# A change to a kernel

A Trainium2 kernel in Tile. Each change is traced through the code before it is run; then its result is given, and at the end why.

## The inputs

From the reference program:

~~~python
kernel_name = 'mk_recurrent_d1_jaxref_r8_4b7ec9'
def setup_inputs(seed: int=0):
    np.random.seed(seed)
    _w = jnp.asarray
    def _L0_attn_setup():
        import jax, jax.numpy as jnp
        import numpy as np
        import math
        B, L, D, H = (32, 64, 512, 32)
        HD = D // H
        key = jax.random.key(seed)
        ks = jax.random.split(key, 9)
        s = 1.0 / math.sqrt(D)
        return {'x': jax.random.normal(ks[0], (B, L, D), jnp.float32), 'Wq': jax.random.normal(ks[1], (D, D), jnp.float32) * s, 'bq': jax.random.normal(ks[2], (D,), jnp.float32) * s, 'Wk': jax.random.normal(ks[3], (D, D), jnp.float32) * s, 'bk': jax.random.normal(ks[4], (D,), jnp.float32) * s, 'Wv': jax.random.normal(ks[5], (D, D), jnp.float32) * s, 'bv': jax.random.normal(ks[6], (D,), jnp.float32) * s, 'Wo': jax.random.normal(ks[7], (D, D), jnp.float32) * s, 'bo': jax.random.normal(ks[8], (D,), jnp.float32) * s}
    _L0_attn_in = _L0_attn_setup()
    def _L0_ffn_setup():
        import jax, jax.numpy as jnp
        import numpy as np
        BATCH, TOK, DIM, OUT = (4, 256, 512, 512)
        E, R, TOP_K = (8, 16, 2)
        SCALING = 16.0 / R
        key = jax.random.key(seed)
        ks = jax.random.split(key, 6)
        return {'x': jax.random.normal(ks[0], (BATCH, TOK, DIM), dtype=jnp.float32), 'W_base': jax.random.normal(ks[1], (OUT, DIM), dtype=jnp.float32) / np.sqrt(DIM), 'b_base': jax.random.normal(ks[2], (OUT,), dtype=jnp.float32) * 0.01, 'W_gate': jax.random.normal(ks[3], (E, DIM), dtype=jnp.float32) * 0.01, 'A': jax.random.normal(ks[4], (E, R, DIM), dtype=jnp.float32) / np.sqrt(DIM), 'B': jax.random.normal(ks[5], (OUT, OUT // OUT * R * 0 + R), dtype=jnp.float32)[None].repeat(E, 0) * 0.0 + jax.random.normal(ks[5], (E, OUT, R), dtype=jnp.float32) * 0.02}
    _L0_ffn_in = _L0_ffn_setup()
    _d = {'L0_attn_x': _L0_attn_in['x'], 'L0_attn_Wq': _L0_attn_in['Wq'], 'L0_attn_bq': _L0_attn_in['bq'], 'L0_attn_Wk': _L0_attn_in['Wk'], 'L0_attn_bk': _L0_attn_in['bk'], 'L0_attn_Wv': _L0_attn_in['Wv'], 'L0_attn_bv': _L0_attn_in['bv'], 'L0_attn_Wo': _L0_attn_in['Wo'], 'L0_attn_bo': _L0_attn_in['bo'], 'L0_ffn_W_base': _L0_ffn_in['W_base'], 'L0_ffn_b_base': _L0_ffn_in['b_base'], 'L0_ffn_W_gate': _L0_ffn_in['W_gate'], 'L0_ffn_A': _L0_ffn_in['A'], 'L0_ffn_B': _L0_ffn_in['B']}
    _x0 = _d['L0_attn_x']
    _d['L0_attn_x'] = jax.random.normal(jax.random.fold_in(jax.random.key(seed), 1), (2, 1024, 512), dtype=_x0.dtype)
    del _x0
    return _d
~~~

## The kernel

This version passes the check below. Parts that the changes do not touch are left out, as marked.

~~~python
from contextlib import ExitStack
import concourse.bass as bass
import concourse.tile as tile
from concourse import mybir
from concourse.masks import make_identity
from concourse._compat import with_exitstack
F32 = mybir.dt.float32
BF16 = mybir.dt.bfloat16
I32 = mybir.dt.int32
AF = mybir.ActivationFunctionType
ALU = mybir.AluOpType
AX = mybir.AxisListType
PSUM = bass.MemoryType.PSUM
ENGINES = {getattr(mybir.EngineType, e) for e in ("PE", "DVE", "Activation", "Pool", "SP")}
P = 128
D = 512
H = 32
HD = 16
HP = 32
VS = HD + 1
VW = H * VS + HP - VS
NG = H // 4
KC = D // P
E = 8
R = 16
ER = E * R
# ... lines 27 to 42 left out
def direct(ctx, tc, sound, x, wq, wk, wv, wo, wb, wa, wg, wB, bq, bk, bv, bo, bb, out):
    nc = tc.nc
    NB, L, _ = x.shape
    C = 512
    NC = L // C
    TT = C // P
    ctx.enter_context(tc.manual_schedule(engines=ENGINES))
    cst = ctx.enter_context(tc.tile_pool(name="cst", bufs=1))
    sb = ctx.enter_context(tc.tile_pool(name="sb", bufs=2))
    small = ctx.enter_context(tc.tile_pool(name="small", bufs=3))
    ps_s = ctx.enter_context(tc.tile_pool(name="ps_s", bufs=2, space=PSUM))
# ... lines 54 to 63 stand in the diff
    first = [x_first[:, t] for t in range(TT)]
    for t in range(TT):
        nc.sync.dma_start(out=first[t], in_=x[0, t * P : (t + 1) * P, :])
    def load_w(src, cols, name, o0=0):
        t = cst.tile([P, KC, cols], F32, name=name)
        nc.sync.dma_start(
# ... lines 70 to 75 stand in the diff
        return t
    b_rows = cst.tile([2 * KC, P], F32, name="b_rows")
    nc.scalar.dma_start(out=b_rows[0:KC], in_=bq.rearrange("(kc p) -> kc p", p=P))
# ... lines 79 to 94 stand in the diff
            return w.rearrange("(kc p) o -> p kc o", p=P)
# ... lines 96 to 105 stand in the diff
    ident = cst.tile([P, P], F32, name="ident")
    make_identity(nc, ident)
    warm = ps_mm.tile([P, D], F32, tag="mm", name="warm")
    for n in range(4 * WARM):
        nc.tensor.matmul(
            warm[:, n % 4 * P : n % 4 * P + P], lhsT=ident, rhs=ident, start=True, stop=True
        )
    b_sb = cst.tile([P, 2 * KC], F32, name="b_sb")
    bq_sb, bk_sb = b_sb[:, 0:KC], b_sb[:, KC : 2 * KC]
    mhalf = cst.tile([P, 1], F32, name="mhalf")
    nc.gpsimd.memset(mhalf, -0.5)
    half = cst.tile([P, 2], F32, name="half")
    for par in range(2):
        nc.vector.tensor_reduce(
            half[:, par : par + 1],
            ident.rearrange("p (s a d) -> p a s d", a=2, d=HD)[:, par],
            AX.XY,
            ALU.add,
        )
    causal = cst.tile([P, P], F32, name="causal")
# ... lines 126 to 130 left out
    rev = cst.tile([P, E], F32, name="rev")
    nc.gpsimd.iota(
        rev, pattern=[[-1, E]], base=E, channel_multiplier=0,
        allow_small_or_imprecise_dtypes=True,
    )
    ones = cst.tile([P, 1], F32, name="ones")
# ... lines 137 to 140 left out
    MM = 0.853
    TR = 0.11
    WAIT = object()
    turned_at, now = {}, [0]
    xns, xnTs, kTs, qTs, vs, gs, oTs = {}, {}, {}, {}, {}, {}, {}
    def mm_tile(name):
        return ps_mm.tile([P, D], F32, tag="mm", name=name)
    def matmul(o, lhsT, rhs, start, stop):
        for j in range(0, P, 32):
            nc.tensor.matmul(
                o[j : j + 32],
                lhsT=lhsT[:, j : j + 32] if len(lhsT.shape) == 2 else lhsT[:, j // 32],
                rhs=rhs,
                start=start,
                stop=stop,
            )
# ... lines 157 to 159 left out
        for t, xt in enumerate(xs):
# ... lines 161 to 170 left out
        for t, xt in enumerate(xs):
# ... lines 172 to 174 left out
    SQ = 32
    NS = P // SQ
    def layernorm_task(b, c):
        xt = chunk_tile(b, c)
# ... lines 179 to 186 left out
        tiles = [xt[:, t] for t in range(TT)]
        for _ in range(3 if b else 2):
            yield WAIT
        s0 = statistics(tiles[0:2])
# ... lines 191 to 197 left out
        xnT = sb.tile([P, KC, C], F32, tag="xnT", bufs=3, name=f"xnT_{b}_{c}")
# ... lines 199 to 223 left out
        xnTs[b, c] = xnT
        turned_at[b, c] = now[0]
    def first_task():
        xnT = sb.tile([P, KC, C], F32, tag="xnT", bufs=3, name="xnT_0_0")
        qT = sb.tile([P, 2, C], F32, tag="qT", bufs=3, name="qT_0_0_0")
        kT = sb.tile([P, C], F32, tag="kT", bufs=4, name="kT_0_0_0")
        xnTs[0, 0], qTs[0, 0, 0], kTs[0, 0, 0] = xnT, qT, kT
# ... lines 231 to 258 left out
        s0 = statistics(first[0:1])
# ... lines 260 to 284 left out
    def qk_task(b, oc, c):
        xnT = xnTs[b, c]
        qk_begun.append((b, oc, c))
        pq = mm_tile("pq")
        for k in range(KC):
            matmul(
                pq, lhsT=wq_sb[oc][:, k, :], rhs=xnT[:, k, :], start=k == 0, stop=k == KC - 1
            )
            if k < KC - 1:
                yield MM
        qT = sb.tile([P, 2, C], F32, tag="qT", bufs=3, name=f"qT_{b}_{oc}_{c}")
        for par in range(2):
            nc.vector.tensor_scalar(
                qT[:, par], pq, bq_sb[:, oc : oc + 1], half[:, par : par + 1], ALU.add, ALU.mult
            )
        qTs[b, oc, c] = qT
        yield MM
        pk = mm_tile("pk")
        for k in range(KC):
            matmul(
                pk, lhsT=wk_sb[oc][:, k, :], rhs=xnT[:, k, :], start=k == 0, stop=k == KC - 1
            )
            if k < KC - 1:
                yield MM
        kT = sb.tile([P, C], F32, tag="kT", bufs=4, name=f"kT_{b}_{oc}_{c}")
        nc.vector.tensor_scalar(kT, pk, bk_sb[:, oc : oc + 1], None, ALU.add)
        kTs[b, oc, c] = kT
        yield MM
    def project(ps, b, i, w, stop=True):
        xnT, t = xnTs[b, i // TT], i % TT
        for k in range(KC):
            matmul(
                ps,
                lhsT=xnT[:, k, t * P : (t + 1) * P],
                rhs=w[:, k, :],
                start=k == 0,
                stop=stop and k == KC - 1,
# ... lines 322 to 342 stand in the diff
        def each(name):
            return small.tile([P, TT], F32, tag=name, bufs=1, name=name)
        def every(name):
            return small.tile([P, TT, E], F32, tag=name, bufs=1, name=name)
        def over(t):
            return t.unsqueeze(2).to_broadcast([P, TT, E])
        mx = each("mx")
        nc.vector.tensor_reduce(mx, lg, AX.X, ALU.max)
        pr = every("pr")
        nc.vector.tensor_tensor(pr, lg, over(mx), ALU.subtract)
        yield WAIT
        nc.scalar.activation(pr, pr, AF.Exp)
        def top(p, n):
# ... lines 356 to 359 left out
            nc.vector.tensor_tensor(
                key, key, rev.unsqueeze(1).to_broadcast([P, TT, E]), ALU.mult
# ... lines 362 to 365 left out
            nc.vector.tensor_tensor(key, key, over(m), ALU.mult)
            return m, key
        m1, r1 = top(pr, 1)
        yield WAIT
        nc.vector.tensor_tensor(pr, pr, r1, ALU.subtract)
# ... lines 371 to 377 left out
        nc.vector.tensor_tensor(
            hw.rearrange("p t (e r) -> p t e r", e=E),
            hl[:, :, 0:ER].rearrange("p t (e r) -> p t e r", e=E),
            r1.unsqueeze(3).to_broadcast([P, TT, E, R]),
            ALU.mult,
# ... lines 383 to 388 left out
        hwT = sb.tile([P, NS, TT, SQ], F32, tag="hwT", bufs=2, name="hwT")
        scr = dram.tile([NS, SQ, NS, TT * SQ], F32, tag="hscr", name="hscr")
# ... lines 391 to 393 left out
        def place():
            for q in range(NS):
                nc.sync.dma_start(
                    out=hwT[q * SQ : (q + 1) * SQ].rearrange("d i t r -> d i (t r)"),
                    in_=scr[:, :, q].rearrange("i d m -> d i m"),
                )
        later.append((now[0] + 1, place))
        hwTs[b, c] = hwT
        turned_at[b, c, "h"] = now[0]
    hls, hwTs, projected_at = {}, {}, {}
    qk_begun = [(0, 0, 0)]
    def route_task(b, c):
        hl = sb.tile([P, TT, ER + E], F32, tag="hl", bufs=1, name="hl")
        for t in range(TT):
            ph = mm_tile("ph")[:, 0 : ER + E]
            for _ in project(ph, b, c * TT + t, wag_sb):
                yield MM * (ER + E) / D
            nc.scalar.copy(hl[:, t], ph)
# ... lines 412 to 433 stand in the diff
        return oTs[b, c]
    def post(n, b, oc, c, avs):
        o = outputs(b, c)[:, oc]
        u = (b * KC + oc) * NC + c
        if u > (units[-1][0] * KC + units[-1][1]) * NC + units[-1][2]:
            u -= 1
        den = dram.tile([2, 4, HD, W], F32, tag="den", name="den")
        back = dram.tile([2, 4, C], F32, tag="back", name="back")
        for par, t in enumerate((o, avs)):
            nc.sync.dma_start(
                out=den[par].rearrange("s j w -> s (j w)"), in_=t[HD - par :: HP]
# ... lines 445 to 447 left out
        def merge():
# ... lines 449 to 453 left out
            nc.gpsimd.tensor_scalar(avs, avs, half[:, 1:2], None, ALU.mult)
        def collect():
            nc.vector.scalar_tensor_tensor(o, o, half[:, 0:1], avs, ALU.mult, ALU.add)
            for par in range(2):
                nc.sync.dma_start(out=avs[HD - par :: HP], in_=back[par])
        def finish():
            rb = sb.tile([P, C], F32, tag="rb", bufs=1, name="rb")
            nc.vector.stream_shuffle(rb, avs, [HD] * HD + [HD - 1] * HD)
            nc.vector.tensor_tensor(o, o, rb, ALU.mult)
            posts.setdefault((b, c), []).append(n + 6 + wait)
        wait = 0 if (b, oc, c) == units[-2] else 1
        later.append((n + 2, spread))
        later.append((n + 3 + wait, merge))
        later.append((n + 4 + wait, collect))
        later.append((n + 6 + wait, finish))
    def post_tile(b, oc, c, t, pars, avs):
        pt2 = mm_tile("pt_o")[:, 0 : 2 * P].rearrange("p (a s r) -> p a s r", a=2, s=4)
# ... lines 471 to 474 left out
        if not last_out:
            last_out.append(sb.tile([P, TT, P], F32, tag="hw", bufs=1, name="olast"))
        rc = rc_last[:, :, t]
        heads = last_out[0][:, t].rearrange("p (s a d) -> p a s d", s=4, a=2)
        for a in pars:
            nc.vector.reciprocal(rc[:, a], pt2[:, a, :, HD - a])
            nc.vector.tensor_tensor(
                heads[:, a],
                pt2[:, a, :, HD * a : HD * a + HD],
                rc[:, a].unsqueeze(2).to_broadcast([P, 4, HD]),
                ALU.mult,
            )
            posted.append(t)
    posts, posted, later, last_out = {}, [], [], []
# ... lines 489 to 525 stand in the diff
        y = sb.tile([P, D], F32, tag="tmp", name="y")
        nc.vector.tensor_tensor(y, po, gs.pop((b, i)), ALU.mult)
        nc.vector.tensor_tensor(y, y, bases[t], ALU.add)
        nc.sync.dma_start(out=out[b, i * P : (i + 1) * P, :], in_=y)
    def whole_task(b, c, t, hold=0):
        turned = []
        yield lambda: turn_last(b, c, t, turned), TR
        while not turned or normalized(b, c) < KC - 1:
            yield WAIT
        y, g = sb.tile([P, D], F32, tag="tmp", name="y"), gs[b, c * TT + t]
        nc.gpsimd.tensor_tensor(y, bo_sb, g, ALU.mult)
        nc.gpsimd.tensor_tensor(bases[t], bases[t], y, ALU.add)
        while now[0] < hold:
            yield WAIT
        po = mm_tile("po")
        for _ in project_out(po, b, c, t, 0, KC):
            yield MM
        finish_tile(b, c, t, po)
        yield MM
    def most_task(b, c, t):
        po = mm_tile("po")
        for _ in project_out(po, b, c, t, 0, KC - 1):
            yield MM
        y, g = sb.tile([P, D], F32, tag="tmp", name="y"), gs[b, c * TT + t]
        nc.vector.tensor_add(y, po, bo_sb)
        nc.gpsimd.tensor_tensor(y, y, g, ALU.mult)
        nc.gpsimd.tensor_tensor(bases[t], bases[t], y, ALU.add)
        yield MM
    def rest_task(b, c, t):
        turned = []
        last_in_range()
        yield lambda: turn_last(b, c, t, turned), TR
        while not turned:
# ... lines 559 to 565 stand in the diff
        nc.tensor.matmul(pn, lhsT=ones, rhs=fine, start=True, stop=True)
        finish_tile(b, c, t, po)
        count = small.tile([1, 1], F32, tag="count", bufs=1, name="count")
        nc.vector.tensor_reduce(count, pn, AX.X, ALU.add)
        nc.vector.tensor_copy(sound, count)
        yield MM
    def in_range(ok, flat, low, high):
        nc.vector.tensor_scalar(ok, flat, high, None, ALU.is_le)
        nc.vector.scalar_tensor_tensor(ok, flat, low, ok, ALU.is_ge, ALU.mult)
# ... lines 575 to 579 left out
    def test_task():
        n = (NB * KC * NC - 1) * W
        ok = sb.tile([P, D], F32, tag="tmp", name="ok")[:, 0:n]
# ... lines 583 to 585 left out
    def unit_steps(c):
        k0 = c * TT
        steps = []
        for par in range(2):
            steps += [[(par, kt, 0, C, 0)] for kt in range(k0 + 1)]
            steps.append([(par, k0 + 1, P, C - P, 0), (par, k0 + 3, C - P, P, C - P)])
        if not c:
            steps[1], steps[2] = steps[2], steps[1]
        steps.append([(par, k0 + 2, 2 * P, 2 * P, 2 * P * par) for par in range(2)])
        return steps
    def last_steps(c):
        k0 = c * TT
        pieces = []
        for t in range(TT):
            for par in range(2):
                for kt in [k0 + t] + list(range(k0 + t)):
                    pieces.append((par, kt, t * P, P, len(pieces) % 4 * P))
        return [pieces[n : n + 4] for n in range(0, len(pieces), 4)]
    units = [(b, oc, c) for b in range(NB) for oc in range(KC) for c in range(NC)]
    units[-3], units[-2] = units[-2], units[-3]
    for n in (1, 2 * KC + 1):
        units[n], units[n + 1] = units[n + 1], units[n]
    plan, starts = [], {}
    for u in units:
# ... lines 610 to 616 stand in the diff
            self.due, self.steps, self.cost, self.after = due, steps, cost, after
            self.takes, self.frees, self.uses = dict(takes), dict(frees), uses
            self.ready = ready or (lambda: True)
            self.begun = self.waiting = False
            for u in uses:
                users[u] = users.get(u, 0) + 1
            tasks.append(self)
        def released(self, n):
            return not self.waiting if self.begun else (
                self.after <= n
                and self.ready()
                and all(room[t] >= k for t, k in self.takes.items())
            )
        def step(self):
            if not self.begun:
                self.begun = True
                for t, k in self.takes.items():
                    room[t] -= k
            try:
                return next(self.steps)
            except StopIteration:
                tasks.remove(self)
                for t, k in self.frees.items():
                    room[t] += k
                for u in self.uses:
                    users[u] -= 1
                    if not users[u]:
                        room[u[0]] += 1
# ... lines 645 to 650 stand in the diff
            s0 = starts[b, 0, c]
            xn = [("xnT", b, c)]
            if not b and not c:
                room["x"] -= 1
                Task(1, first_task(), 8 * MM, takes={"xnT": 1, "qT": 1, "kT": 1}, uses=xn)
            else:
                Task(
                    s0 - 4, layernorm_task(b, c), 0.0, after=s0 - (40 if c == 0 else 30) if b else -9,
                    takes={"x": 1, "xnT": 1}, frees={"x": 1},
                )
            turned_ = lambda u=(b, c): now[0] > turned_at.get(u, now[0]) + 3
            for oc in range(KC):
                if oc or b or c:
                    Task(
                        starts[b, oc, c] - 1, qk_task(b, oc, c), 8 * MM, takes={"qT": 1, "kT": 1},
                        uses=xn,
# ... lines 667 to 675 stand in the diff
                ready=turned_,
            )
            Task(
# ... lines 679 to 699 stand in the diff
                )
                for t in range(TT - 1):
                    last_but_one = t == TT - 2
                    Task(
                        len(plan) + 9 if last_but_one else len(plan) - 1,
                        whole_task(b, c, t, len(plan) - 1 if last_but_one else 0),
                        4 * MM + TR, after=before, ready=lambda t=t: posted.count(t) == 2,
                    )
                Task(
                    len(plan), most_task(b, c, TT - 1), 3 * MM, after=before,
                    ready=lambda b=b, c=c: normalized(b, c) == KC - 1,
                )
                Task(
                    len(plan) + 1, rest_task(b, c, TT - 1), MM + TR, after=before,
                    ready=lambda: posted.count(TT - 1) == 2,
                )
    tasks.sort(key=lambda x: x.due)
    total = sum(x.cost for x in tasks)
    last_work = 16 * MM + 4 * TR
    spent = 0.0
    late, active = [], []
    def turn_late():
        late.sort(key=lambda x: x[0])
        late.pop(0)[1]()
        for x in tasks:
            x.waiting = False
    def fill(n):
        nonlocal spent
        now[0] = n
        within = 0 <= n < len(plan)
        for x in tasks:
            x.waiting = False
        begin = starts[units[-1]] + 2
        even = (total - spent) / max(1, len(plan) - n)
        if n == len(plan) - 1:
            even = 2 * MM
        share = spent + (min(even, (total - last_work - spent) / (begin - n)) if n < begin else even)
        while True:
            free = [x for x in tasks if x.cost and x.released(n)]
            if not free or free[0].due > n + 1:
                due = [x.steps.__name__ for x in tasks if x.cost and x.due <= n + 1]
                if due:
                    assert late, (n, due)
                    turn_late()
                    continue
                if not free or spent + MM / 2 >= share:
                    break
            task = active[0] if active else free[0]
            active[:] = [task]
            cost = task.step()
            if cost is None or cost is WAIT:
                task.waiting = True
                active.clear()
            elif isinstance(cost, tuple):
                late.append((n, cost[0]))
                spent += cost[1]
            else:
                spent += cost
        for x in [x for x in later if x[0] <= n]:
            later.remove(x)
            x[1]()
        for x in [x for x in tasks if not x.cost and x.released(n)]:
# ... lines 762 to 767 stand in the diff
    avs_now, avs_last = {}, {}
    def scores(n):
        (b, oc, c), pieces, _, _ = plan[n]
        ss = [ps_s.tile([P, 2, C], F32, tag="s", name=f"s{p}") for p in range(2)]
        for m, (par, kt, q0, w, col) in enumerate(pieces):
            kT = kTs[b, oc, kt // TT]
            for s in range(4):
                rows = slice(32 * s, 32 * s + 32)
                nc.tensor.matmul(
                    ss[s // 2][:, s % 2, col : col + w],
                    lhsT=kT[rows, kt % TT * P : kt % TT * P + P],
                    rhs=qTs[b, oc, c][rows, par, q0 : q0 + w],
# ... lines 780 to 782 left out
        pt = sb.tile([P, 4, C], F32, tag="pt", name="pt")
        for pair in range(2):
            nc.scalar.activation(pt[:, 2 * pair : 2 * pair + 2], ss[pair], AF.Exp, scale=0.25)
        return pt
    def masked(n, pt):
        (b, oc, c), pieces, _, _ = plan[n]
        cols = [col for _, kt, q0, _, col in pieces if kt * P == c * C + q0]
        if cols:
            gap = cols[-1] - cols[0]
            for pair in range(2):
                hs = slice(2 * pair, 2 * pair + 2)
                if gap == C // 2:
                    d = pt[:, hs].rearrange("p h (m q) -> p h m q", m=2)[:, :, :, 0:P]
                    mask = causal.unsqueeze(1).unsqueeze(1).to_broadcast([P, 2, 2, P])
# ... lines 797 to 803 left out
    def values(n, pt):
# ... lines 805 to 807 left out
        for par, kt, q0, w, col in pieces:
# ... lines 809 to 815 left out
            for s in range(4):
                h = 8 * oc + 2 * s + par
                nc.tensor.matmul(
                    avs_now[par][32 * s : 32 * s + 32, q0 : q0 + w],
                    lhsT=vs[b, kt][:, h * VS - HD * par : h * VS - HD * par + HP],
# ... lines 821 to 824 left out
        if (b, oc, c) == units[-1]:
            for par, kt, q0, _, _ in pieces:
                t = q0 // P
                if kt * P != c * C + q0 - P or not (par or t == TT - 1):
                    continue
                pars = [par] if t == TT - 1 else [0, 1]
                if t not in avs_last:
                    avs_last[t] = sb.tile([P, C], F32, tag="avs", name="avs")
# ... lines 833 to 835 left out
                late.append((n + 2, lambda a=(b, oc, c, t, pars, avs): post_tile(*a)))
        elif is_last:
            nc.vector.tensor_copy(outputs(b, c)[:, oc], avs_now[0])
            avs = sb.tile([P, C], F32, tag="avs", name="avs")
            nc.vector.tensor_copy(avs, avs_now[1])
            post(n, b, oc, c, avs)
    fill(-2)
    pts = {}
    for n, ((b, oc, c), _, _, is_last) in enumerate(plan):
        pts[n] = scores(n)
        if is_last:
            room["qT"] += 1
            room["kT"] += 2 if c == NC - 1 else 0
# ... lines 849 to 855 stand in the diff
    values(last, pts.pop(last))
    third = next(x for x in tasks if x.begun)
    third.step()
    turn_late()
    while late or tasks:
        fill(last + 99)
def general(
    ctx,
# ... lines 864 to 867 left out
    wv: bass.AP,
    wo: bass.AP,
    wb: bass.AP,
# ... lines 871 to 879 left out
):
    nc = tc.nc
    NB, L, _ = x.shape
    NCH = L // 256
    cst = ctx.enter_context(tc.tile_pool(name="cst", bufs=1))
    sb = ctx.enter_context(tc.tile_pool(name="sb", bufs=2))
    small = ctx.enter_context(tc.tile_pool(name="small", bufs=3))
    ps_s = ctx.enter_context(tc.tile_pool(name="ps_s", bufs=2, space=PSUM))
    ps_mm = ctx.enter_context(tc.tile_pool(name="ps_mm", bufs=2, space=PSUM))
    ps_tr = ctx.enter_context(tc.tile_pool(name="ps_tr", bufs=1, space=PSUM))
    ps_av = ctx.enter_context(tc.tile_pool(name="ps_av", bufs=1, space=PSUM))
    def load_x(b, i):
        xt = sb.tile([P, D], F32, tag="x", bufs=5, name=f"x_{b}_{i}")
        nc.sync.dma_start(out=xt, in_=x[b, i * P : (i + 1) * P, :])
        return xt
    xs = {(0, 0): load_x(0, 0), (0, 1): load_x(0, 1)}
    def load_w(src, cols, name, eng):
        t = cst.tile([P, KC, cols], F32, name=name)
        eng.dma_start(out=t, in_=src.rearrange("(kc p) o -> p kc o", p=P))
        return t
# ... lines 900 to 910 left out
    wv_sb = load_w(wv, D, "wv_sb", nc.sync)
    bv_sb = load_b(bv, "bv_sb")
    wb_sb = load_w(wb, D, "wb_sb", nc.scalar)
    wB_sb = cst.tile([P, D], F32, name="wB_sb")
    nc.sync.dma_start(out=wB_sb, in_=wB)
    bb_sb = load_b(bb, "bb_sb")
    wo_sb = load_w(wo, D, "wo_sb", nc.sync)
    bo_sb = load_b(bo, "bo_sb")
# ... lines 919 to 950 left out
    def layernorm_T(b, i):
        xt = xs[b, i]
# ... lines 953 to 960 left out
        xn = sb.tile([P, D], F32, tag="xn", bufs=1, name="xn")
# ... lines 962 to 965 left out
        xnT = sb.tile([P, KC, P], F32, tag="xnT", name="xnT")
        nc.scalar.copy(xnT.rearrange("p k t -> p (k t)"), pt)
        return xnT
    def project(ps, xnT, w, stop=True):
        for k in range(KC):
            nc.tensor.matmul(
                ps, lhsT=xnT[:, k, :], rhs=w[:, k, :], start=(k == 0), stop=stop and k == KC - 1
            )
    def routed(xnT):
# ... lines 975 to 1016 left out
        hwT = sb.tile([P, P], F32, tag="hwT", name="hwT")
# ... lines 1018 to 1033 left out
    def front(b, c):
        if c == 0:
            batch[b] = {"kT": [], "v": []}
        kTs, vs = batch[b]["kT"], batch[b]["v"]
# ... lines 1038 to 1040 left out
        kT = sb.tile([P, NG, 256], F32, tag="kT", bufs=5, name=f"kT_{b}_{c}")
        kTs.append(kT)
        qT = sb.tile([P, NG, 256], F32, tag="qT", name=f"qT_{b}_{c}")
        gs = []
        for i in (2 * c, 2 * c + 1):
            cols = slice((i % 2) * P, (i % 2) * P + P)
            qtok, ktok = qtoks[i % 2], ktoks[i % 2]
            xnT = layernorm_T(b, i)
# ... lines 1049 to 1069 left out
            for g in range(NG):
                for u in range(nu):
# ... lines 1072 to 1074 left out
                    for k0 in range(0, n, 256):
                        k1 = min(n, k0 + 256)
                        for j in range(4):
                            rows = slice(32 * j, 32 * j + HD)
# ... lines 1079 to 1104 left out
                if g == 1:
# ... lines 1106 to 1109 left out
                    vh = v[:, 0 : H * VS].rearrange("p (h r) -> p h r", h=H)
# ... lines 1111 to 1117 left out
                elif g == 3:
                    hwT = routed(xnT)
                elif g == 5:
                    pb = ps_mm.tile([P, D], F32, tag="mm", name="pb")
                    project(pb, xnT, wb_sb, stop=False)
                    nc.tensor.matmul(pb, lhsT=hwT, rhs=wB_sb, start=False, stop=True)
                    gt = sb.tile([P, D], F32, tag="g", bufs=4, name=f"g_{b}_{i}")
                    nc.vector.tensor_add(gt, pb, bb_sb)
                    eg = sb.tile([P, D], F32, tag="tmp", name="eg")
# ... lines 1127 to 1136 left out
    def back(b, c, qT, gs, step):
        kTs, vs = batch[b]["kT"], batch[b]["v"]
        otok = sb.tile([P, 2, D], F32, tag="otok", bufs=1, name="otok")
        for g in range(NG):
            av = ps_av.tile([P, 256], F32, tag="av", name="av")
            for t in range(c + 1):
                n = 384 if t == c else 512
                ss = [ps_s.tile([P, 2, 512], F32, tag="s", name=f"s2{p}") for p in range(2)]
                for half in range(2):
                    q0 = P if t == c and half else 0
                    for j in range(4):
                        rows = slice(32 * j, 32 * j + HD + 1)
# ... lines 1149 to 1197 left out
        for t in range(2):
# ... lines 1199 to 1206 left out
            po = ps_mm.tile([P, D], F32, tag="mm", name="po")
            project(po, oT, wo_sb)
            y = sb.tile([P, D], F32, tag="tmp", name="y")
# ... lines 1210 to 1229 left out
    for n, (b, c) in enumerate(chunks):
        qT, gs = cur.rest()
# ... lines 1232 to 1234 left out
_OUT = (2, 1024, 512)
def kernel(**inputs):
# ... lines 1237 to 1261 left out
    for name, a in laid.items():
        a = _np.ascontiguousarray(a)
        arrays[f"in_{name}_dram"] = a
        args.append(
            nc.dram_tensor(
# ... lines 1267 to 1269 left out
    args.append(nc.dram_tensor("out_0_dram", _OUT, _mybir.dt.float32, kind="ExternalOutput").ap())
# ... lines 1271 to 1274 left out
~~~

## The check

Each version is built for the chip and then run in the instruction-level simulator with its race detector on. The run must end, and the outputs must be finite and agree with the reference within bounds. A version can fail by a data race, a semaphore race, a deadlock, NaN or inf, wrong values, a read of memory that it has not written, or a refusal by the build. The simulator fills memory that was never written with NaN and refuses most reads of bytes that still belong to an earlier tile. Tile gives a tile its slot at its first write; tiles of one tag take their slots in the order in which the code first writes them, while other ready work may be reordered; a deadlock over slots is found when the kernel is built.

## Change 1, to the kernel above

~~~diff
--- before.py
+++ after.py
@@ -54,10 +54,6 @@
     dram = ctx.enter_context(tc.tile_pool(name="dram", bufs=2, space=bass.MemoryType.DRAM))
     ps_mm = ctx.enter_context(tc.tile_pool(name="ps_mm", bufs=2, space=PSUM))
     ps_av = ctx.enter_context(tc.tile_pool(name="ps_av", bufs=2, space=PSUM))
-    def load_x(b, i):
-        xt = sb.tile([P, D], F32, tag="xr", name=f"xr_{b}_{i}")
-        nc.sync.dma_start(out=xt, in_=x[b, i * P : (i + 1) * P, :])
-        return xt
     def chunk_tile(b, c):
         return sb.tile([P, TT, D], F32, tag="x", bufs=1, name=f"x_{b}_{c}")
     x_first = chunk_tile(0, 0)
@@ -70,6 +66,10 @@
             out=t, in_=src.rearrange("(kc p) o -> p kc o", p=P)[:, :, o0 : o0 + cols]
         )
         return t
+    def load_whole(src, name):
+        t = sb.tile([P, KC, D], F32, tag="xnT", bufs=3, name=name)
+        nc.sync.dma_start(out=t, in_=src.rearrange("(kc p) o -> p kc o", p=P))
+        return t
     def load_b(src, name):
         t = cst.tile([P, D], F32, name=name)
         nc.sync.dma_start(out=t, in_=src.partition_broadcast(P))
@@ -79,16 +79,14 @@
     nc.scalar.dma_start(out=b_rows[KC : 2 * KC], in_=bk.rearrange("(kc p) -> kc p", p=P))
     wq_sb = [load_w(wq, P, "wq_sb0")]
     wk_sb = [load_w(wk, P, "wk_sb0")]
-    wv_sb = load_w(wv, D, "wv_sb")
+    wv_sb = load_whole(wv, "wv")
     bv_sb = load_b(bv, "bv_sb")
     for oc in range(1, KC):
         wq_sb.append(load_w(wq, P, f"wq_sb{oc}", oc * P))
         wk_sb.append(load_w(wk, P, f"wk_sb{oc}", oc * P))
     wag_sb = cst.tile([P, KC, ER + E], F32, name="wag_sb")
-    wb_sb = cst.tile([P, KC, D], F32, name="wb_sb")
     wB_sb = cst.tile([P, D], F32, name="wB_sb")
     bb_sb = cst.tile([P, D], F32, name="bb_sb")
-    wo_sb = cst.tile([P, KC, D], F32, name="wo_sb")
     bo_sb = cst.tile([P, D], F32, name="bo_sb")
     def load_rest():
         def by_rows(w):
@@ -96,10 +94,8 @@
         for dst, src in (
             (wag_sb[:, :, 0:ER], by_rows(wa)),
             (wag_sb[:, :, ER:], by_rows(wg)),
-            (wb_sb, by_rows(wb)),
             (wB_sb, wB),
             (bb_sb, bb.partition_broadcast(P)),
-            (wo_sb, by_rows(wo)),
             (bo_sb, bo.partition_broadcast(P)),
         ):
             nc.sync.dma_start(out=dst, in_=src)
@@ -322,21 +318,217 @@
             )
             if k < KC - 1:
                 yield
+    def value_tile(b, c):
+        vt = sb.tile([P, TT, VW], F32, tag="v", bufs=3, name=f"v_{b}_{c}")
+        nc.gpsimd.memset(heads(vt)[:, :, :, HD : HD + 1], 1.0)
+        nc.gpsimd.memset(vt[:, :, H * VS : VW], 0.0)
+        return vt
+    def heads(vt):
+        return vt[:, :, 0 : H * VS].rearrange("p t (h r) -> p t h r", h=H)
+    first_v = []
     def v_task(b, i):
+        if not first_v:
+            first_v.append(value_tile(b, 0))
         pv = mm_tile("pv")
         for _ in project(pv, b, i, wv_sb):
             yield MM
-        v = sb.tile([P, VW], F32, tag="v", bufs=12, name=f"v_{b}_{i}")
-        vh = v[:, 0 : H * VS].rearrange("p (h r) -> p h r", h=H)
-        nc.gpsimd.memset(vh[:, :, HD : HD + 1], 1.0)
-        nc.gpsimd.memset(v[:, H * VS : VW], 0.0)
         nc.vector.tensor_add(
-            vh[:, :, 0:HD],
+            heads(first_v[0])[:, i, :, 0:HD],
             pv.rearrange("p (h r) -> p h r", h=H),
             bv_sb.rearrange("p (h r) -> p h r", h=H),
         )
-        vs[b, i] = v
+        vs[b, i] = first_v[0][:, i]
         yield MM
+    BK = C // 2
+    PARTS = ("11", "t2", "21", "t3", "t1", "22", "t4")
+    weights = {"v": (wv, bv_sb), "gate": (wb, bb_sb), "out": (wo, bo_sb)}
+    stages = (
+        [("v", 0, 1), ("gate", 0, 0), ("gate", 0, 1), ("v", 1, 0), ("out", 0, 0), ("v", 1, 1)]
+        + [("out", 0, 1), ("gate", 1, 0), ("gate", 1, 1), ("out", 1, 0)]
+    )
+    parts = [(k, j) for k in range(len(stages)) for j in range(len(PARTS))]
+    NWP = 6
+    places, used, issued = {}, [0], [0]
+    combined, b_diff, sums, sums_at, ended = {}, {}, {}, {}, [0]
+    def combine_task(name, w=None):
+        src, bias = weights[name]
+        w = w or load_whole(src, f"w_{name}")
+        for _ in range(2):
+            yield WAIT
+        at = lambda i, j: w[:, 2 * i : 2 * i + 2, BK * j : BK * j + BK]
+        s = sb.tile([P, 4, 2, BK], F32, tag="sums", bufs=1, name="wsum")
+        nc.vector.tensor_tensor(s[:, 0], at(0, 1), at(0, 0), ALU.subtract)
+        nc.vector.tensor_tensor(s[:, 1], at(1, 1), s[:, 0], ALU.subtract)
+        yield WAIT
+        nc.vector.tensor_tensor(s[:, 2], at(1, 1), at(0, 1), ALU.subtract)
+        nc.vector.tensor_tensor(s[:, 3], at(1, 0), s[:, 1], ALU.subtract)
+        kept = dram.tile([P, 4, 2, BK], F32, tag=f"kept_{name}", bufs=1, name="kept")
+        nc.sync.dma_start(out=kept, in_=s)
+        d = cst.tile([P, BK], F32, name=f"bd_{name}")
+        nc.vector.tensor_tensor(d, bias[:, 0:BK], bias[:, BK:D], ALU.subtract)
+        combined[name], b_diff[name] = kept, d
+    def issue_parts():
+        while issued[0] < len(parts) and issued[0] - used[0] < NWP:
+            k, j = parts[issued[0]]
+            name = stages[k][0]
+            if name not in combined:
+                return
+            part = PARTS[j]
+            w = sb.tile([P, 2, BK], F32, tag="wp", bufs=NWP, name=f"w{part}")
+            if part[0] == "t":
+                src = combined[name][:, int(part[1]) - 1]
+            else:
+                r, o = (BK * (int(a) - 1) for a in part)
+                src = weights[name][0][r : r + BK, o : o + BK].rearrange("(k p) o -> p k o", p=P)
+            nc.sync.dma_start(out=w, in_=src)
+            places[k, j] = w
+            issued[0] += 1
+    def tokens(k):
+        name, b, c = stages[k]
+        a = oTs[b, c] if name == "out" else xnTs[b, c]
+        return lambda i, j: a[:, 2 * j : 2 * j + 2, BK * i : BK * i + BK]
+    def sums_task(k):
+        at = tokens(k)
+        s = sb.tile([P, 4, 2, BK], F32, tag="sums", bufs=1, name="asum")
+        nc.vector.tensor_tensor(s[:, 0], at(1, 0), at(1, 1), ALU.add)
+        nc.vector.tensor_tensor(s[:, 1], s[:, 0], at(0, 0), ALU.subtract)
+        sums[k], sums_at[k] = s, now[0]
+        yield WAIT
+        nc.vector.tensor_tensor(s[:, 2], at(0, 0), at(1, 0), ALU.subtract)
+        nc.vector.tensor_tensor(s[:, 3], at(0, 1), s[:, 1], ALU.subtract)
+    def block_task(k, slot, final, more=None):
+        name, b, c = stages[k]
+        at, s = tokens(k), sums[k]
+        bias = weights[name][1]
+        def like(o, t):
+            t = t.rearrange("p (h r) -> p h r", r=HD) if len(o.shape) == 4 else t
+            return t.unsqueeze(1).to_broadcast(o.shape)
+        def add(o, ps, t):
+            if len(o.shape) == 4:
+                ps = ps.rearrange("p (i h r) -> p i h r", i=2, r=HD)
+            else:
+                ps = ps.rearrange("p (i o) -> p i o", i=2)
+            nc.vector.tensor_tensor(o, ps, t, ALU.add)
+        def product(ps, a, start=True):
+            w = places.pop((k, used[0] - k * len(PARTS)))
+            for i in range(2):
+                for kc in range(2):
+                    matmul(
+                        ps[:, i * BK : i * BK + BK],
+                        lhsT=a[:, kc, i * P : i * P + P],
+                        rhs=w[:, kc],
+                        start=start and i + kc == 0,
+                        stop=i + kc == 2,
+                    )
+                if not i:
+                    yield MM
+            used[0] += 1
+        s11, s12, s21, s22 = slot(0, 0), slot(0, 1), slot(1, 0), slot(1, 1)
+        p1 = mm_tile("p1")
+        yield from product(p1, at(0, 0))
+        add(s12, p1, like(s12, bias[:, BK:D]))
+        yield MM
+        p6 = mm_tile("p6")
+        yield from product(p6, s[:, 1])
+        add(s12, p6, s12)
+        yield MM
+        yield from product(p1, at(0, 1), False)
+        yield MM
+        if more:
+            more(p1, 0, 0)
+        add(s11, p1, like(s11, bias[:, 0:BK]))
+        final(0, 0)
+        if more:
+            yield MM
+        p7 = mm_tile("p7")
+        yield from product(p7, s[:, 2])
+        add(s22, p7, s12)
+        nc.vector.tensor_tensor(s21, s22, like(s21, b_diff[name]), ALU.add)
+        yield MM
+        p5 = mm_tile("p5")
+        yield from product(p5, s[:, 0])
+        add(s12, p5, s12)
+        if not more:
+            add(s22, p5, s22)
+            final(1, 1)
+        yield MM
+        p3 = mm_tile("p3")
+        yield from product(p3, s[:, 3])
+        yield MM
+        if more:
+            more(p3, 0, 1)
+        add(s12, p3, s12)
+        final(0, 1)
+        if more:
+            yield MM
+            more(p5, 1, 1)
+            add(s22, p5, s22)
+            final(1, 1)
+            yield MM
+        p4 = mm_tile("p4")
+        yield from product(p4, at(1, 1))
+        yield MM
+        if more:
+            more(p4, 1, 0)
+        add(s21, p4, s21)
+        final(1, 0)
+        ended[0] += 1
+        if more:
+            yield MM
+    def values_task(k):
+        _, b, c = stages[k]
+        vt = value_tile(b, c)
+        for t in range(TT):
+            vs[b, c * TT + t] = vt[:, t]
+        hv = heads(vt)
+        slot = lambda i, j: hv[:, 2 * i : 2 * i + 2, H // 2 * j : H // 2 * (j + 1), 0:HD]
+        yield from block_task(k, slot, lambda i, j: None)
+    def block_of(t):
+        return lambda i, j: t[:, 2 * i : 2 * i + 2, BK * j : BK * j + BK]
+    def gate_task(k):
+        _, b, c = stages[k]
+        gt = sb.tile([P, TT, D], F32, tag="g", bufs=2, name=f"g_{b}_{c}")
+        g = block_of(gt)
+        def more(ps, i, j):
+            for t in range(2):
+                matmul(
+                    ps[:, t * BK : t * BK + BK],
+                    lhsT=hwTs[b, c][:, :, 2 * i + t],
+                    rhs=wB_sb[:, BK * j : BK * j + BK],
+                    start=False,
+                    stop=t == 1,
+                )
+        def final(i, j):
+            sg = sb.tile([P, 2, BK], F32, tag="tmp", name="sg")
+            nc.scalar.activation(sg, g(i, j), AF.Tanh, scale=0.5)
+            nc.gpsimd.tensor_scalar(sg, sg, 0.5, 0.5, ALU.mult, ALU.add)
+            nc.gpsimd.tensor_tensor(g(i, j), g(i, j), sg, ALU.mult)
+        yield from block_task(k, g, final, more)
+        for t in range(TT):
+            gs[b, c * TT + t] = gt[:, t]
+        g_tiles[b, c] = gt
+    def out_task(k):
+        _, b, c = stages[k]
+        y, g = block_of(chunk_tile(b, c)), block_of(g_tiles[b, c])
+        order = [(0, 0), (1, 1), (0, 1), (1, 0)]
+        xts = {}
+        def block(t, i, j):
+            rows = slice(c * C + BK * i, c * C + BK * i + BK)
+            return t[b, rows, BK * j : BK * j + BK].rearrange("(t p) o -> p t o", p=P)
+        def load():
+            i, j = order[len(xts)]
+            xts[i, j] = sb.tile([P, 2, BK], F32, tag="xr", name=f"xr_{b}_{c}_{i}{j}")
+            nc.sync.dma_start(out=xts[i, j], in_=block(x, i, j))
+        def final(i, j):
+            nc.gpsimd.tensor_tensor(y(i, j), y(i, j), g(i, j), ALU.mult)
+            nc.gpsimd.tensor_tensor(y(i, j), y(i, j), xts[i, j], ALU.add)
+            nc.sync.dma_start(out=block(out, i, j), in_=y(i, j))
+            if len(xts) < 4:
+                load()
+        load()
+        load()
+        yield from block_task(k, y, final)
+    g_tiles = {}
     def routed_task(b, c):
         hl = hls.pop((b, c))
         lg = hl[:, :, ER : ER + E]
@@ -412,22 +604,6 @@
             yield MM * (ER + E) / D
         hls[b, c] = hl
         projected_at[b, c] = now[0]
-    def gate_task(b, i):
-        pb = mm_tile("pb")
-        for _ in project(pb, b, i, wb_sb, stop=False):
-            yield MM
-        yield MM
-        matmul(
-            pb, lhsT=hwTs[b, i // TT][:, :, i % TT], rhs=wB_sb, start=False, stop=True
-        )
-        gt = sb.tile([P, D], F32, tag="g", bufs=8, name=f"g_{b}_{i}")
-        nc.vector.tensor_add(gt, pb, bb_sb)
-        sg = sb.tile([P, D], F32, tag="tmp", name="sg")
-        nc.scalar.activation(sg, gt, AF.Tanh, scale=0.5)
-        nc.gpsimd.tensor_scalar(sg, sg, 0.5, 0.5, ALU.mult, ALU.add)
-        nc.gpsimd.tensor_tensor(gt, gt, sg, ALU.mult)
-        gs[b, i] = gt
-        yield MM
     def outputs(b, c):
         if (b, c) not in oTs:
             oTs[b, c] = sb.tile([P, KC, C], F32, tag="oT", name=f"oT_{b}_{c}")
@@ -489,37 +665,25 @@
     def project_out(po, b, c, t, k0, k1):
         for k in range(k0, k1):
             matmul(
-                po, lhsT=oTs[b, c][:, k, t * P : t * P + P], rhs=wo_sb[:, k, :],
+                po, lhsT=oTs[b, c][:, k, t * P : t * P + P], rhs=whole_wo[0][:, k, :],
                 start=k == k0, stop=k == k1 - 1,
             )
             if k < k1 - 1:
                 yield
-    def out_task(b, c):
-        for t in range(TT):
-            i = c * TT + t
-            xt = load_x(b, i)
-            po = mm_tile("po")
-            for _ in project_out(po, b, c, t, 0, KC):
-                yield MM
-            y = sb.tile([P, D], F32, tag="tmp", name="y")
-            nc.vector.tensor_add(y, po, bo_sb)
-            nc.gpsimd.tensor_tensor(y, y, gs.pop((b, i)), ALU.mult)
-            nc.gpsimd.tensor_tensor(y, y, xt, ALU.add)
-            nc.sync.dma_start(out=out[b, i * P : (i + 1) * P, :], in_=y)
-            yield MM
     def turn_last(b, c, t, turned):
         pt = mm_tile("pt_y")[:, 0:P]
         nc.tensor.transpose(pt, last_out[0][:, t], ident)
         nc.scalar.copy(oTs[b, c][:, KC - 1, t * P : t * P + P], pt)
         turned.append(t)
-    bases = {}
+    bases, whole_wo = {}, []
     def bases_task(b, c):
-        xt = chunk_tile(b, c)
+        xt = sb.tile([P, TT, D], F32, tag="xnT", bufs=3, name="x_last")
         nc.sync.dma_start(
             out=xt, in_=x[b, c * C : (c + 1) * C].rearrange("(t p) d -> p t d", p=P)
         )
         for t in range(TT):
             bases[t] = xt[:, t]
+        whole_wo.append(load_whole(wo, "wo"))
         yield 0.0
     def finish_tile(b, c, t, po):
         i = c * TT + t
@@ -559,7 +723,7 @@
             yield WAIT
         po = mm_tile("po")
         matmul(
-            po, lhsT=oTs[b, c][:, KC - 1, t * P : t * P + P], rhs=wo_sb[:, KC - 1],
+            po, lhsT=oTs[b, c][:, KC - 1, t * P : t * P + P], rhs=whole_wo[0][:, KC - 1],
             start=True, stop=True,
         )
         pn = mm_tile("pn")[0:1, 0:NF]
@@ -610,7 +774,7 @@
         starts[u] = len(plan)
         steps = unit_steps(u[2]) if u != units[-1] else last_steps(u[2])
         plan += [(u, s, n == 0, n == len(steps) - 1) for n, s in enumerate(steps)]
-    room = {"x": 1, "xnT": 3, "qT": 3, "kT": 4, "v": 12, "hl": 1, "hwT": 2, "g": 8}
+    room = {"x": 1, "xnT": 2, "qT": 3, "kT": 4, "v": 3, "hl": 1, "hwT": 2, "g": 2, "sums": 1}
     users = {}
     class Task:
         def __init__(self, due, steps, cost, after=-9, takes=(), ready=None, frees=(), uses=()):
@@ -645,6 +809,16 @@
                 return None
     def normalized(b, c):
         return sum(n < now[0] for n in posts.get((b, c), []))
+    def stage(task, what, due, cost, takes, uses, ready, frees=()):
+        k = stages.index(what)
+        Task(
+            due - 2, sums_task(k), 0.0, takes={"sums": 1},
+            ready=lambda: ended[0] == k and ready(),
+        )
+        Task(
+            due, task(k), cost, takes=takes, uses=uses, frees={"sums": 1, **dict(frees)},
+            ready=lambda: now[0] > sums_at.get(k, now[0]) and (k, 1) in places,
+        )
     tasks = []
     for b in range(NB):
         for c in range(NC):
@@ -667,9 +841,24 @@
                         ready=lambda u=units[units.index((b, oc, c)) - 1], t=turned_: u in qk_begun
                         and t(),
                     )
-            for t in range(TT):
-                use = s0 + ((5, 6, 13, 6) if c else (1, 3, 5, 3))[t]
-                Task(use, v_task(b, c * TT + t), 4 * MM, takes={"v": 1}, uses=xn, ready=turned_)
+            if not b and not c:
+                room["v"] -= 1
+                for t in range(TT):
+                    Task(
+                        s0 + (1, 3, 5, 3)[t], v_task(b, t), 4 * MM, uses=xn + [("xnT", "wv")],
+                        ready=turned_,
+                    )
+                Task(
+                    3, combine_task("v", wv_sb), 0.0, after=1, takes={"sums": 1},
+                    frees={"sums": 1}, uses=[("xnT", "wv")],
+                )
+                for n, name in enumerate(("gate", "out")):
+                    Task(
+                        16 + n, combine_task(name), 0.0, after=9, takes={"sums": 1, "xnT": 1},
+                        frees={"sums": 1, "xnT": 1}, ready=lambda n=n: ended[0] > 0 and len(combined) > n,
+                    )
+            else:
+                stage(values_task, ("v", b, c), s0 + (5 if c else 1), 14 * MM, {"v": 1}, xn, turned_)
             done = starts[b, KC - 1, c] + len(unit_steps(c))
             Task(
                 done - 16, route_task(b, c), TT * KC * MM * (ER + E) / D, takes={"hl": 1}, uses=xn,
@@ -679,21 +868,19 @@
                 done - 14, routed_task(b, c), 0.0, takes={"hwT": 1}, frees={"hl": 1},
                 ready=lambda u=(b, c): now[0] > projected_at.get(u, now[0]),
             )
-            for t in range(TT):
-                Task(
-                    done - 11 + 2 * t, gate_task(b, c * TT + t), 5 * MM, takes={"g": 1},
-                    uses=xn + [("hwT", b, c)], ready=lambda u=(b, c, "h"): now[0] > turned_at.get(u, now[0]) + 2,
-                )
+            stage(
+                gate_task, ("gate", b, c), done - 4, 18 * MM, {"g": 1}, xn + [("hwT", b, c)],
+                lambda u=(b, c, "h"): now[0] > turned_at.get(u, now[0]) + 2,
+            )
             if (b, c) != (NB - 1, NC - 1):
                 by = min(len(plan) - 3, done + (21 if c else 17))
-                Task(
-                    by, out_task(b, c), 16 * MM, after=done + 2, frees={"g": TT},
-                    ready=lambda b=b, c=c: normalized(b, c) == KC
-                    and all((b, c * TT + t) in gs for t in range(TT)),
+                stage(
+                    out_task, ("out", b, c), by, 14 * MM, {"x": 1}, [("g", b, c)],
+                    lambda b=b, c=c: normalized(b, c) == KC and (b, c) in g_tiles, {"x": 1},
                 )
             else:
                 before = starts[b, KC - 1, c] + 2
-                Task(len(plan) - 9, bases_task(b, c), 0.0, after=before, takes={"x": 1})
+                Task(len(plan) - 9, bases_task(b, c), 0.0, after=before, takes={"xnT": 2})
                 Task(
                     len(plan) - 1, test_task(), 0.0, after=before,
                     ready=lambda: sum(len(x) for x in posts.values()) == len(units) - 1,
@@ -762,6 +949,7 @@
             said = x.step()
             while said is not None and said is not WAIT:
                 said = x.step()
+        issue_parts()
         for _ in range(1 if active else 2):
             if late and (min(x[0] for x in late) <= n or not within):
                 turn_late()
@@ -849,7 +1037,7 @@
         if n > 0:
             values(n - 1, pts.pop(n - 1))
             if plan[n - 1][0][1:] == (KC - 1, NC - 1) and plan[n - 1][3]:
-                room["v"] += NC * TT
+                room["v"] += NC
         masked(n, pts[n])
         fill(n)
     last = len(plan) - 1
~~~

### Trace

1. Hunks in order.
- `load_x` goes; `load_whole` puts [P, KC, D] into tag `xnT` (bufs 3).
- `wv_sb` becomes such a tile; const `wb_sb`, `wo_sb` and their loads go.
- `value_tile`: one [P, TT, VW] tile per chunk, tag `v`, bufs 3. `combine_task`, `issue_parts`, `sums_task`, `block_task` and three users are new: tags `sums` (1), `wp` (6), `kept_*` in DRAM, `bd_*`, `g` (2), `xr`, PSUM tag `mm` (2).
- The old `gate_task` and `out_task` go; `bases_task` uses two `xnT` slots; `whole_wo` replaces `wo_sb`.
- `room`, `stage`, the tasks, `issue_parts()` in `fill`, and `room["v"] += NC`.

2. Is the algebra right? Weights: `s[:,0]`=B12-B11=T1, `s[:,1]`=B22-T1=T2, `s[:,2]`=B22-B12=T3, `s[:,3]`=B21-T2. Tokens: S1=A21+A22, S2=S1-A11, S3=A11-A21, S4=A12-S2. `PARTS` "11","t2","21","t3","t1","22","t4" meets A11, S2, A12, S3, S1, S4, A22, in the order of the products. s12 = P1+b2+P6; p1 gains A12·B21, so s11 is right; s22 = s12+P7; s21 = s22+(b1-b2); then P5 goes to s12 and s22, S4·B22 to s12, and A22·(B21-T2) to s21. This is Winograd's form with the sign inside t4, and the biases come out b1, b2, b1, b2. Closed.

3. PSUM flags: `start=start and i + kc == 0`. The first matmul per quadrant clears the bank's bits; i=1 then writes columns 256..511 with bits clear and overwrites. The Trainium skill's PSUM page states this rule, and that a stop flag has no effect. The second product into p1 runs with start False, so bits are set and it adds. `more(p5,1,1)` adds the LoRA part after `add(s12, p5, s12)`, so only s22 gets it; p1, p3 and p4 likewise each serve one block by then. Closed.

4. Can two live `mm` tiles block a third? At the yield inside p6, p1 and p6 are both unfinished; in the gate p5 and p3 likewise. Another mm tile written on the tensor queue there would wait for ever. `active[0]` keeps the same task, since block_task yields no WAIT. The remaining route is `turn_late()`: printed late entries are `post_tile` and those from tuple yields in cost tasks. With NB=2, KC=4, NC=2, steps are 5 per c=0 unit, 13 per c=1 unit; the plan has 144, with starts[(1,3,1)]=131. In the last unit the first ready value tile is at piece 9, step 2, n=133, handled a step later with `n + 2`, so about 135 or later.

5. Is out(1,0) finished by then? by=min(141, 118+17)=135. At fill(134) `free[0].due` is 135 = n+1, so the loop does not break until it ends. Its gate(1,1), due 140, precedes it by `ended[0] == k`. Work is about 330 MM over 144 steps, near 2.3 MM a step; some 25 MM remain at 133, of which 16 belong to the last tasks. Out needs 14, so it begins near 131, after the gate. The exact figures depend on hidden lines, but no printed line breaks it. The late tiles then meet no open pair. Hidden layernorm and router transposes seem to go through `scr` in DRAM; those lines are left out.

6. Can `places.pop` miss? At most six parts are out and `issue_parts` runs once a fill, so a block must span two fills. v(0,1), due 15, can be forced only in fill(14); it is released some fills before, provided layernorm turns early enough (left out), and spends about 2 MM per fill. The same spread puts `s[:,2:4]`, written at the next zero-cost pass, before p7 is traced: p7 comes after 6 MM. out(0,0): v(1,0) is forced in fill(72), sums at its end, block from 73, forced in 75. Closed on the printed rate.

7. Who writes v before it is read? `values_task` fills `vs` before the data. Unit (0,0,1) starts at 10; kt=4 is step 14, its values are traced at loop 15, after fill(14), which forces the due-15 task. (1,0): due 73, forced in 72, read at 73. (1,1): due 87, kt=4 is step 86, read at 87. The ones column and the padding are set by the memsets of `value_tile`. Closed.

8. Slots. xnT: wv, xnT(0,0), xnT(0,1) hold three, room 2; wv returns one after four v tasks and the combine. Gate and out combines take and return one. At 133 `bases_task` takes two; (1,0) is free by then. v: 3-1, two more, then +2 at n=72 before (1,1). g: freed by out(0,0), out(0,1) before gates (1,0), (1,1). oT: unit (1,0,0) ends at 76 and writes at 77, after out(0,0) forced in 75; (1,1) writes at 95, out(0,1) due 93.

9. `whole_wo[0]` in `most_task`: ready needs three posts of (1,1); the third is unit (1,2,1), which ends at 130 and gives n+6=136, so release is 137 at the earliest, after bases at 133. Closed.

10. Space per partition: minus 24 KiB of weights; plus wp 12, sums 8, bd 3; v and g unchanged. Net about -1 KiB. Operands: each DVE op has one PSUM input; gpsimd touches SBUF only; `lhsT=hwTs[b, c][:, :, 2 * i + t]` is 3-D and the helper indexes `j // 32`. The `xts` load order matches the calls of `final` without `more`: (0,0),(1,1),(0,1),(1,0).

11. `kept` is written by one DMA and read by later ones. The skill's DMA page says queue order does not order them; Tile tracks the DRAM tile and inserts the wait.

12. Weighing: no certain fault is found. The riskiest access is the PSUM pair p1/p6 held across a yield; the forced finish of out(1,0) before the late tiles closes it. Unseen schedule lines leave some deadlock or build-assert risk. The forecast is a pass.

Verdict before the run: it passes the check (chance of passing: 73 in 100).

### Result

The version deadlocked.

~~~text
DeadlockException: Deadlock detected!
Tile wsum_1093 (needed by I-1094, InstTensorTensor from kernel.py::360) is waiting for a slot of tag 'sums' of pool 'sb' (bufs=1); all of that tag's slots are held by asum_1029.
If the tiles on a line above must be live at the same time, raise bufs= for their tag or give some of them another tag.
  line 1459, in kernel: with _tile.TileContext(nc) as tc:
~~~

## Trying a fix

The deadlock: wsum_1093, first written by I-1094 at line 360 in `combine_task`, waits for the one 'sums' slot (bufs=1) that asum_1029 holds. `fill` lists all released zero-cost tasks before it steps any, so `sums_task` and `combine_task` can both take the single "sums" of `room`; which combine it was is not printed, likely "gate". `sums_task` also never asks for its weights in `combined`, without which `issue_parts` returns. The same change slips again at (9, 6): `NWP` is 6, a stage has seven parts, and `issue_parts` runs once a fill, so a block forced through in one fill runs out. Such a block would also read `s[:, 2]` before `sums_task` resumes in that fill's later pass. The repair tried below rechecks the room, asks for the weights, refills after each product, and writes all four sums before the block may start.

~~~diff
--- before.py
+++ after.py
@@ -394,7 +394,7 @@
         nc.vector.tensor_tensor(s[:, 1], s[:, 0], at(0, 0), ALU.subtract)
         sums[k], sums_at[k] = s, now[0]
-        yield WAIT
         nc.vector.tensor_tensor(s[:, 2], at(0, 0), at(1, 0), ALU.subtract)
         nc.vector.tensor_tensor(s[:, 3], at(0, 1), s[:, 1], ALU.subtract)
+        yield 0.0
     def block_task(k, slot, final, more=None):
         name, b, c = stages[k]
@@ -424,4 +424,5 @@
                     yield MM
             used[0] += 1
+            issue_parts()
         s11, s12, s21, s22 = slot(0, 0), slot(0, 1), slot(1, 0), slot(1, 1)
         p1 = mm_tile("p1")
@@ -814,5 +815,5 @@
         Task(
             due - 2, sums_task(k), 0.0, takes={"sums": 1},
-            ready=lambda: ended[0] == k and ready(),
+            ready=lambda: ended[0] == k and what[0] in combined and ready(),
         )
         Task(
@@ -947,4 +948,6 @@
             x[1]()
         for x in [x for x in tasks if not x.cost and x.released(n)]:
+            if not x.released(n):
+                continue
             said = x.step()
             while said is not None and said is not WAIT:
~~~

Only one task can now hold "sums", and no stage takes it before its weights exist. After each product one part has been used, so a refill stays within six slots and its wait is on matmuls already written; (9, 6) is then in `places`. The four sums stand before any product, and the block's start is not delayed. No space is added. A late schedule assert, an open PSUM pair or a wrong slot order near the end remains possible. Chance of passing: 70 in 100.

The patched version stopped with an error in the simulator.

~~~text
RuntimeError: I-873: start=False matmul into p1_770 outside an open accumulation group in that PSUM bank (none started, already stopped, or the data belongs to another group): missing start=True?
~~~

### A second try, on top of the first

The run shows the deadlock and the missing (9, 6) gone; a fault that they hid now shows. The message says that I-873 is a start=False matmul into p1_770 with no open group in its bank. In `block_task` the first product into p1 ends with `stop=i + kc == 2`, is read for s12, and then `product(p1, at(0, 1), False)` adds to it. The stop has closed the group. The gate makes the same slip four times: `more` adds with `start=False` to p1, p3, p4 and p5 after their last stop. The repair tried here keeps every addition inside its group, and reads only finished ones. Here A12·B21 gets its own tile, s11 starts from s12 plus `b_diff` before p6, each column half is one whole group with its `more` part inside, and the part for s22, whose p5 is read earlier for s12, gets a tile of its own.

~~~diff
--- before.py
+++ after.py
@@ -410,5 +410,5 @@
                 ps = ps.rearrange("p (i o) -> p i o", i=2)
             nc.vector.tensor_tensor(o, ps, t, ALU.add)
-        def product(ps, a, start=True):
+        def product(ps, a, extra=None):
             w = places.pop((k, used[0] - k * len(PARTS)))
             for i in range(2):
@@ -418,7 +418,9 @@
                         lhsT=a[:, kc, i * P : i * P + P],
                         rhs=w[:, kc],
-                        start=start and i + kc == 0,
-                        stop=i + kc == 2,
+                        start=kc == 0,
+                        stop=kc == 1 and not extra,
                     )
+                if extra:
+                    more(ps, extra[0], extra[1], i)
                 if not i:
                     yield MM
@@ -429,4 +431,5 @@
         yield from product(p1, at(0, 0))
         add(s12, p1, like(s12, bias[:, BK:D]))
+        nc.vector.tensor_tensor(s11, s12, like(s11, b_diff[name]), ALU.add)
         yield MM
         p6 = mm_tile("p6")
@@ -434,9 +437,8 @@
         add(s12, p6, s12)
         yield MM
-        yield from product(p1, at(0, 1), False)
+        p2 = mm_tile("p2")
+        yield from product(p2, at(0, 1), more and (0, 0))
         yield MM
-        if more:
-            more(p1, 0, 0)
-        add(s11, p1, like(s11, bias[:, 0:BK]))
+        add(s11, p2, s11)
         final(0, 0)
         if more:
@@ -450,26 +452,24 @@
         yield from product(p5, s[:, 0])
         add(s12, p5, s12)
+        add(s22, p5, s22)
         if not more:
-            add(s22, p5, s22)
             final(1, 1)
         yield MM
         p3 = mm_tile("p3")
-        yield from product(p3, s[:, 3])
+        yield from product(p3, s[:, 3], more and (0, 1))
         yield MM
-        if more:
-            more(p3, 0, 1)
         add(s12, p3, s12)
         final(0, 1)
         if more:
             yield MM
-            more(p5, 1, 1)
-            add(s22, p5, s22)
+            p8 = mm_tile("p8")
+            for t in range(2):
+                more(p8, 1, 1, t, True)
+            add(s22, p8, s22)
             final(1, 1)
             yield MM
         p4 = mm_tile("p4")
-        yield from product(p4, at(1, 1))
+        yield from product(p4, at(1, 1), more and (1, 0))
         yield MM
-        if more:
-            more(p4, 1, 0)
         add(s21, p4, s21)
         final(1, 0)
@@ -491,13 +491,12 @@
         gt = sb.tile([P, TT, D], F32, tag="g", bufs=2, name=f"g_{b}_{c}")
         g = block_of(gt)
-        def more(ps, i, j):
-            for t in range(2):
-                matmul(
-                    ps[:, t * BK : t * BK + BK],
-                    lhsT=hwTs[b, c][:, :, 2 * i + t],
-                    rhs=wB_sb[:, BK * j : BK * j + BK],
-                    start=False,
-                    stop=t == 1,
-                )
+        def more(ps, i, j, t, start=False):
+            matmul(
+                ps[:, t * BK : t * BK + BK],
+                lhsT=hwTs[b, c][:, :, 2 * i + t],
+                rhs=wB_sb[:, BK * j : BK * j + BK],
+                start=start,
+                stop=True,
+            )
         def final(i, j):
             sg = sb.tile([P, 2, BK], F32, tag="tmp", name="sg")
~~~

Each half now opens, adds and stops in turn; the second half's start clears bits only, so the first half's data stands and nothing is added to it later. Task costs, part order and slots are unchanged, and no PSUM tile is held open beside another. The new additions are b_diff to s11 and p8 to s22, which keep the algebra. What remains is rounding of the longer sums, a wrong value elsewhere or a race that the earlier stop hid. Chance of passing: 77 in 100.

The patched version passed the check.

The run confirms that all hunks together cure the deadlock and satisfy the simulator's group rule; it was not run on a chip. No hunk was tested alone. The tries' "(9, 6)" comes from no message printed here, and "a block forced through in one fill" rests partly on left-out schedule lines. "The stop has closed the group" holds for the simulator, not for trn2's bits. The patch gives up accumulating A12·B21 into p1 in PSUM.

## Why change 1 failed

`takes` protects a slot only if the count is tested just before each take; `step` subtracts without testing. Before the change no tag with a single slot had so many zero-cost claimants.

The second fault has another rule. For this kernel's matmuls the simulator accepts start=False only inside an open group, and a stop closes the group. On trn2, the Trainium skill's PSUM page says, the last-matmul flag has no observable effect and the bits stay set, so those additions would have summed. On trn2 the second patch therefore mends no fault; it serves the simulator's rule.

The window of parts has a third: six parts cannot carry a block of seven products unless a refill comes before the seventh.

On a chip. The build stops while the instructions are being ordered, so no program exists and nothing reaches a chip.

The trace in hindsight. Step 8, "Slots.", counted xnT, v, g and oT but not `sums`, the tag with one slot and the most new users. No step opened `for x in [x for x in tasks if not x.cost and x.released(n)]`, where listing comes before `room[t] -= k`.

Comparing the conditions would have shown the risk: the combines of `gate` and `out` need `ended[0] > 0`, `sums_task(1)` needs `ended[0] == 1`, and all take `sums`. Steps 5 and 6 used due dates as the latest times, but no step asked how early routing can run: it may run well before `done - 16`, which is 43 for the first chunk.

Step 3 argued from the chip's bits, which is sound there, but the check also follows groups. Step 6 relied on a block spanning two fills, which the printed code does not enforce. Step 12's "no certain fault" rested on these gaps.

To carry over. When a change adds several tasks that take one counted slot, check that the count is tested again immediately before each take, and not once for a list of tasks that are then all stepped. Where a matmul adds to a PSUM tile written earlier, check also that its group is still open, since the simulator demands it.
